# A change to a kernel

A Trainium2 kernel in raw Bass. Each change is traced through the code before it is run; then its result is given, and at the end why.

## The inputs

The reference program's inputs, by name, type and shape:

~~~text
x: float32 [1, 2048, 256]
ctx_1024: float32 [1, 1601, 256]
mask_BxSxS2_ik0: int32 [1, 2048, 1601]
g_xattn: float32 [2]
g_ffn: float32 [2]
L0_xattn_wq: float32 [256, 256]
L0_xattn_bq: float32 [256]
L0_xattn_wk: float32 [256, 256]
L0_xattn_bk: float32 [256]
L0_xattn_wv: float32 [256, 256]
L0_xattn_bv: float32 [256]
L0_xattn_wo: float32 [256, 256]
L0_xattn_bo: float32 [256]
L0_ffn_w1s: float32 [256, 1024]
L0_ffn_w2s: float32 [256, 1024]
L0_ffn_w3s: float32 [1024, 256]
L0_ffn_W1: float32 [8, 256, 1024]
L0_ffn_W2: float32 [8, 256, 1024]
L0_ffn_W3: float32 [8, 1024, 256]
L0_ffn_Wg: float32 [256, 8]
L1_xattn_wq: float32 [256, 256]
L1_xattn_bq: float32 [256]
L1_xattn_wk: float32 [256, 256]
L1_xattn_bk: float32 [256]
L1_xattn_wv: float32 [256, 256]
L1_xattn_bv: float32 [256]
L1_xattn_wo: float32 [256, 256]
L1_xattn_bo: float32 [256]
L1_ffn_W_gate_router: float32 [256, 8]
L1_ffn_expert_bias: float32 [8]
L1_ffn_Wg: float32 [8, 256, 192]
L1_ffn_Wu: float32 [8, 256, 192]
L1_ffn_Wd: float32 [8, 192, 256]
L1_ffn_Wg_s: float32 [256, 192]
L1_ffn_Wu_s: float32 [256, 192]
L1_ffn_Wd_s: float32 [192, 256]
~~~

## The kernel

This version passes the check below. Parts that the changes do not touch are left out, as marked.

~~~python
from contextlib import ExitStack
# ... lines 2 to 7 stand in the diff
ACT = mybir.ActivationFunctionType
AX = mybir.AxisListType
P = 128
T = 2048
D = 256
S = 1601
H = 16
DK = D // H
DB = D // P
QT = T // P
KT = -(-S // P)
# ... lines 19 to 28 stand in the diff
E = 8
RING = 3
# ... lines 31 to 36 stand in the diff
            eng.wait_ge(sem, value)
    else:
        eng.wait_ge(sem, value)
        if apart:
            eng.nop(nofuse=True)
class Scope:
    used = []
    def __init__(self, nc, ctx, stage):
        self.nc, self.ctx, self.stage = nc, ctx, stage
    def sb(self, name, shape, dt):
        return self.ctx.enter_context(self.nc.sbuf_tensor(f"{self.stage}_{name}", shape, dt))
    def ps(self, name, shape, dt):
        return self.ctx.enter_context(self.nc.psum_tensor(f"{self.stage}_{name}", shape, dt))
    def sem(self, name):
        made = self.ctx.enter_context(self.nc.semaphore(f"{self.stage}_{name}"))
        Scope.used.append(made.num)
        return made
def clear_semaphores(nc):
# ... lines 55 to 62 left out
    with nc.Block() as block:
        @block.gpsimd
# ... lines 65 to 75 stand in the diff
            pool.memset(const["ident"][:, :], 0.0).then_inc(filled, 1)
            pool.memset(const["ident_bf"][:, :], 0.0).then_inc(filled, 1)
            for n, m in enumerate((const["ident"], const["ident_bf"])):
                pool.wait_ge(filled, n + 1)
                pool.affine_select(out=m[:, :], in_=m[:, :], compare_op=ALU.not_equal, fill=1.0, base=0,
                                   pattern=[[-1, P]], channel_multiplier=1).then_inc(made, 1)
            pool.memset(const["ones"][:, :], 1.0).then_inc(filled, 1)
            pool.memset(const["zeros"][:, :], 0.0).then_inc(made, 1)
            pool.memset(const["earlier"][:, :], 1.0).then_inc(filled, 1)
            pool.wait_ge(filled, 4)
            pool.affine_select(out=const["earlier"][:, :], in_=const["earlier"][:, :], compare_op=ALU.is_gt, fill=0.0,
                               base=0, pattern=[[1, P]], channel_multiplier=-1).then_inc(made, 1)
            pool.wait_ge(made, 4)
            for n in range(const["number"].shape[1]):
                pool.memset(const["number"][:, n:n + 1], float(n)).then_inc(made, 1)
        @block.sync
        def _(sp):
# ... lines 93 to 98 stand in the diff
            act.activation(const["gates"][:, :], raw[:, :], ACT.Tanh).then_inc(gated, 1)
def prepare_context(nc, io, const, scratch, mask_q, unseen, x_now, stats):
    with ExitStack() as ctx:
        sc = Scope(nc, ctx, "ctx")
        order = "kvqo"
        names = [f"L{l}_xattn_w{w}" for w in order for l in range(2)]
        NW, WR, LOADS, VR = len(names), 4, 4, 2
# ... lines 106 to 108 left out
        c_t = sc.sb("c_t", [P, DB, S], F32)
        wk_t = sc.sb("wk_t", [P, 2, DB, D], F32)
# ... lines 111 to 118 stand in the diff
        ones = sc.sb("ones", [P, 1], BF16)
        bank = [sc.ps(f"bank{n}", [P, CH], F32) for n in range(4)]
        w_in = [sc.sem(f"w_in_{w}") for w in order]
        b_in, bv_in = sc.sem("b_in"), sc.sem("bv_in")
        c_in = [sc.sem(f"c_in{n}") for n in range(LOADS)]
        turned, copied = sc.sem("turned"), sc.sem("copied")
        b_turned, b_copied = sc.sem("b_turned"), sc.sem("b_copied")
        c_turned, c_copied = sc.sem("c_turned"), sc.sem("c_copied")
        k_ready, k_copied = sc.sem("k_ready"), sc.sem("k_copied")
        v_ready, v_added = sc.sem("v_ready"), sc.sem("v_added")
        v_stored = [sc.sem(f"v_stored{n}") for n in range(VR)]
        split = sc.sem("split")
        x_in, counted = sc.sem("x_in"), sc.sem("counted")
        k_stored = [sc.sem(f"k_stored{b}") for b in range(DB)]
# ... lines 133 to 137 left out
        chunks = [(l, b, c) for l, b in units for c in range(len(PIECES))]
        per = -(-(KT - 1) // LOADS)
        @block.gpsimd
        def _(pool):
# ... lines 142 to 144 left out
            for t in range(1, QT):
                pool.wait_ge(made, t + 1)
                pool.wait_ge(merged, t)
                pool.tensor_tensor(tile_sum[:, :], tile_sum[:, :], mask_q[:, t], ALU.add).then_inc(merged, 1)
        @block.sync
        def _(sp):
            def load_mask(t):
                if t >= 2:
                    sp.wait_ge(made, t - 1)
                sp.dma_start(raw[:, t % 2], io["mask_BxSxS2_ik0"][0, t * P:(t + 1) * P, :]).then_inc(landed[t % 2], 16)
            def load_weights(first, end):
                for n in range(first, end):
                    if n >= WR:
                        sp.wait_ge(turned, n - WR + 1)
# ... lines 159 to 162 left out
            load_mask(1)
            for n, (l, b) in enumerate(units):
# ... lines 165 to 171 stand in the diff
                    sp.dma_start(x_now[:, :, :], io["x"][0].rearrange("(t p) d -> p t d", p=P)).then_inc(x_in, 16)
            for kt in range(KT):
                kn = keys_of(kt)
                sp.wait_ge(v_added, kt + 1)
                sp.dma_start(scratch["v"][:, kt * P:kt * P + kn, :].rearrange("l p d -> p l d"), v_out[0:kn, kt % VR])\
# ... lines 177 to 181 left out
            for b in range(DB):
                sp.wait_ge(k_stored[b], 16 * 2 * PART)
        @block.tensor
        def _(pe):
            def turn_weight(n):
# ... lines 187 to 193 left out
                last.then_inc(turned, 1)
            for kt in range(KT):
                load = min(kt // per, LOADS - 1)
                pe.wait_ge(c_in[load], 16 if load < LOADS - 1 else 32)
                if kt >= 2:
                    pe.wait_ge(c_copied, kt - 1)
                kn = keys_of(kt)
# ... lines 201 to 207 left out
                turn_weight(n)
            pe.wait_ge(copied, 4)
# ... lines 210 to 216 stand in the diff
                                     start=(db == 0), stop=(db == DB - 1))
                last.then_inc(k_ready, 1)
            for kt in range(KT):
                if kt >= 2:
                    pe.wait_ge(v_added, kt - 1)
                kn = keys_of(kt)
                for db in range(DB):
# ... lines 224 to 230 stand in the diff
            pe.wait_ge(b_copied, 1)
            pe.wait_ge(merged, QT)
            for kt in range(KT):
                kn = keys_of(kt)
                pe.matmul(unseen[0:kn, kt:kt + 1], tile_sum[:, kt * P:kt * P + kn], ones[:, :], start=True, stop=True)
        @block.scalar
        def _(act):
# ... lines 238 to 241 left out
            act.dma_start(c_nat[0:keys_of(KT - 1), KT - 1], io["ctx_1024"][0, (KT - 1) * P:S, :])\
                .then_inc(c_in[LOADS - 1], 16)
            for n, name in enumerate(["L0_xattn_bq", "L0_xattn_bk", "L1_xattn_bq", "L1_xattn_bk"]):
                act.dma_start(b_nat[DB * n:DB * n + DB, :], io[name].rearrange("(b p) -> b p", p=P)).then_inc(b_in, 16)
            for l in range(2):
                for dst, name in ((bv[:, l], f"L{l}_xattn_bv"), (const["bo"][:, l], f"L{l}_xattn_bo")):
                    act.dma_start(dst, io[name].rearrange("(a n) -> a n", a=1).broadcast_to([P, D])).then_inc(bv_in, 16)
            def copy_weight(n):
                w, l = divmod(n, 2)
                dst = (wk_t[:, l], wv_t[:, :, l], const["wq_t"][:, l], const["wo_t"][:, l])[w]
                act.wait_ge(turned, n + 1)
                act.activation(dst, bank[n % 2][:, :].rearrange("p (b d) -> p b d", b=DB), ACT.Copy).then_inc(copied, 1)
            act.wait_ge(b_turned, 1)
            act.activation(const["bqk"][:, :], unseen[:, 0:4 * DB], ACT.Copy).then_inc(b_copied, 1)
            for n in range(4):
                copy_weight(n)
            act.wait_ge(b_copied, 1)
            for n, (l, b, c) in enumerate(chunks):
# ... lines 260 to 268 stand in the diff
        def _(dve):
            def convert(t):
                dve.wait_ge(landed[t % 2], 16 * (t // 2 + 1))
                dve.tensor_scalar(mask_q[:, t], raw[:, t % 2], 0.0, NEG, ALU.is_equal, ALU.mult).then_inc(made, 1)
            for kt in range(KT):
                kn = keys_of(kt)
                dve.wait_ge(c_turned, kt + 1)
                dve.tensor_copy(c_t[:, :, kt * P:kt * P + kn],
                                bank[2 + kt % 2][:, 0:DB * P].rearrange("p (b k) -> p b k", b=DB)[:, :, 0:kn])\
                    .then_inc(c_copied, 1)
# ... lines 279 to 288 stand in the diff
                dve.wait_ge(v_ready, kt + 1)
                if kt >= VR:
                    dve.wait_ge(v_stored[kt % VR], 16 * (kt // VR))
                dve.tensor_tensor(v_out[0:kn, kt % VR].rearrange("p l d -> p (l d)"), bank[2 + kt % 2][0:kn, :],
                                  bv[0:kn].rearrange("p l d -> p (l d)"), ALU.add).then_inc(v_added, 1)
                if AHEAD * len(units) + kt < QT:
                    convert(AHEAD * len(units) + kt)
# ... lines 296 to 311 stand in the diff
        self.KT = -(-size // P)
        self.late = late
        self.maxima_at = maxima_at
        self.copy_at = late + 1
        self.sums_at = min(late + 2, self.KT - 1)
        assert sum(n for _, n in pieces) == size and self.KT % RING == 1
    def keys_of(self, kt):
        return min(P, self.S - kt * P)
    def slice(self, k0, size):
        return slice(k0, k0 + size) if isinstance(self.first, int) else bass.ds(self.first + k0, size)
# ... lines 322 to 339 left out
def find_window(dve, turned, choice, window, ends_turned, stepped):
    first, last, start, fits, room = (choice[:, n:n + 1] for n in range(5))
    dve.wait_ge(ends_turned, 1)
    dve.tensor_reduce(first, turned[:, 0], AX.X, ALU.min).then_inc(stepped, 1)
    dve.tensor_reduce(last, turned[:, 1], AX.X, ALU.max).then_inc(stepped, 1)
    dve.wait_ge(stepped, 2)
    dve.tensor_scalar(start, first, float(S - WINDOW), None, ALU.min).then_inc(stepped, 1)
# ... lines 347 to 353 left out
def prepare_mask(nc, const, keys, mask_all, mask_q, mask_k):
    with ExitStack() as ctx:
        sc = Scope(nc, ctx, f"mask{keys.KT}")
        KT = keys.KT
        FIRST = min(8, KT)
        turn = [sc.ps(f"turn{n}", [P, 2 * FIRST * P], BF16) for n in range(2)]
        cut, turned, copied = sc.sem("cut"), sc.sem("turned"), sc.sem("copied")
# ... lines 361 to 377 stand in the diff
                    kn = keys.keys_of(kt)
                    last = pe.transpose(turn[t % 2][0:kn, kt * P:(kt + 1) * P], mask_q[:, t, kt * P:kt * P + kn],
                                        const["ident_bf"][:, :])
                last.then_inc(turned, 1)
        @block.scalar
        def _(act):
            for t in range(QT):
                act.wait_ge(turned, t + 1)
                src = turn[t % 2][:, :].rearrange("p (k q) -> p k q", q=P)
                for p, a, b in runs:
                    act.activation(mask_k[0:p, a:b, t * P:(t + 1) * P], src[0:p, a:b], ACT.Copy).then_inc(copied, 1)
def normalise(nc, const, stage, x_in, stats, x_nt, x_n):
    with ExitStack() as ctx:
        sc = Scope(nc, ctx, stage)
# ... lines 392 to 395 left out
        bank = [sc.ps(f"bank{n}", [P, CH], F32) for n in range(4)]
        spread, stable, rooted, inverted = (sc.sem(n) for n in ("spread", "stable", "rooted", "inverted"))
        scaled, turned = sc.sem("scaled"), sc.sem("turned")
# ... lines 399 to 425 left out
        def _(pe):
            for n in range(QT // 2):
                if n >= 4:
                    pe.wait_ge(copied[n % 2], (n - 4) // 2 + 1)
                for t in (2 * n, 2 * n + 1):
                    pe.wait_ge(scaled, t + 1)
                    for b in range(DB):
                        last = pe.transpose(bank[n % 4][:, ((t % 2) * DB + b) * P:((t % 2) * DB + b + 1) * P],
                                            x_n[:, t, b * P:(b + 1) * P], const["ident"][:, :])
                last.then_inc(turned, 1)
def project_queries(nc, const, scratch, l, x_nt, unseen=None, window=None):
# ... lines 437 to 444 stand in the diff
        bias_ready, numbered, scored, stepped = (sc.sem(n) for n in ("bias_ready", "numbered", "scored", "stepped"))
        if unseen is not None:
# ... lines 447 to 449 left out
            turned = unseen[0:1, 2 * P:4 * P].rearrange("a (n p) -> a n p", p=P)
# ... lines 451 to 453 left out
        halves = [(b, c) for b in range(DB) for c in range(0, NC, 2)]
        scale = float(DK) ** -0.5
        @block.gpsimd
        def _(pool):
            if unseen is not None:
                pool.iota(key_int[:, :], pattern=[[P, KT]], base=0, channel_multiplier=1).then_inc(numbered, 1)
                pool.wait_ge(numbered, 1)
                pool.tensor_copy(key[:, :], key_int[:, :]).then_inc(numbered, 1)
        @block.tensor
# ... lines 463 to 469 stand in the diff
                last.then_inc(ready, 1)
            if unseen is not None:
# ... lines 472 to 476 left out
        def _(act):
            act.activation(bias[:, :], const["bqk"][:, 2 * l * DB:(2 * l + 1) * DB], ACT.Copy, scale=scale)\
                .then_inc(bias_ready, 1)
# ... lines 480 to 505 stand in the diff
    tail_rows = S - (KT - 1) * P
# ... lines 507 to 521 stand in the diff
        p_bank = [sc.ps(f"p_bank{n}", [P, CH], F32) for n in range(RING)]
        o_bank = sc.ps("o_bank", [P, CH], F32)
        stack_in = [sc.sem(f"stack_in{n}") for n in range(RING)]
        values_in = sc.sem("values_in")
# ... lines 526 to 536 stand in the diff
        pv_done = sc.sem("pv_done")
# ... lines 538 to 546 stand in the diff
        assert ENTRIES % RING == 0
        def entries(mx, tail, fresh):
            steps, n = [], 0
            for s in range(KT):
                now = list(range(cuts[s], cuts[s + 1])) if mx else []
                if fresh and s == keys.maxima_at[0]:
                    now.insert(keys.maxima_at[1] if mx else 0, "maxima")
                now += ["sums"] * (s == keys.sums_at and tail)
                steps.append([(what, n + k) for k, what in enumerate(now)])
                n += len(now)
            return steps, n
        def entries_before(i):
# ... lines 559 to 564 stand in the diff
            return p_bank[ring_of(i, n)]
        def iterations(eng, body):
            def once(i):
                body(i, i % RING, i < H, i >= 2, 1 <= i <= H)
# ... lines 569 to 579 left out
        def pv_step(i, slot, s, tail, fresh):
            if s <= LATE:
                return (i - 2, (slot - 2) % RING, KT - LATE + s - 1) if tail else None
            return (i - 1, (slot - 1) % RING, s - 1 - LATE) if fresh else None
        @block.sync
# ... lines 585 to 594 stand in the diff
                    sp.wait_ge(tail_zero, 1)
                sp.dma_start(values[0:keys_of(kt), kt], scratch["v"][l, keys.slice(kt * P, keys_of(kt)), :])\
# ... lines 597 to 607 stand in the diff
                    load(i + 1, (slot + 1) % RING)
            def loop_body(i, slot, mx, tail, fresh):
                body(i, slot, mx, tail, fresh)
# ... lines 611 to 619 left out
            for i in range(H - RING, H + 1):
                body(i, i % RING, True, True, True)
            sp.wait_ge(cleared, 16 * len(clears))
        @block.gpsimd
        def _(pool):
# ... lines 625 to 632 stand in the diff
            def body(i, slot, mx, tail, fresh):
                if mx:
                    if not isinstance(i, int) or i >= RING:
                        wait(pool, pv_done, (i - 2) * KT, apart=True)
                    pool.tensor_copy(v_st[:, slot, :, 0:DK], values[:, :, bass.ds(i * DK, DK)]).then_inc(v_ready, 1)
# ... lines 638 to 644 stand in the diff
                if what == "maxima":
                    wait(pe, max_ready, i)
                    last = pe.transpose(bank[0:QT, 0:P], row_max[:, (slot - 1) % RING, :], const["ident"][:, :])
                elif what == "sums":
                    wait(pe, o_copied, i - 1)
                    for b in range(NC):
# ... lines 651 to 673 stand in the diff
                if kt == 0:
                    wait(pe, v_ready, h + 1)
                    if not isinstance(h, int) or h >= 1:
                        wait(pe, o_copied, h)
                wait(pe, exp_done, h * (2 * KT) + (2 * kt + 2))
# ... lines 679 to 683 left out
            def body(i, slot, mx, tail, fresh):
                if mx:
                    wait(pe, stack_in[slot], (i - slot) * (16 * LOADS // RING) + 16 * LOADS)
# ... lines 687 to 713 stand in the diff
                        wait(act, pv_done, (i - 1) * KT)
                        if not isinstance(i, int) or i >= 3:
                            wait(act, entry_ready, entries_before(i - 1) + sums_at)
                        act.activation(o_sb[:, :], o_bank[:, :], ACT.Copy).then_inc(o_copied, 1)
                    if now:
                        h, hs, kt = now
                        kn = keys_of(kt)
                        if not isinstance(h, int) or KT * h + kt >= RING:
# ... lines 722 to 734 stand in the diff
                if masked:
                    dve.tensor_tensor_reduce(junk[:, ring_of(i, n), 0:kn], bank_of(i, n)[:, 0:kn],
                                             mask_q[:, t, k0:k0 + kn], 1.0, -3.0e38, ALU.add, ALU.max, dst)\
                        .then_inc(entry_done, 1)
                else:
                    dve.tensor_reduce(dst, bank_of(i, n)[:, 0:kn], AX.X, ALU.max).then_inc(entry_done, 1)
# ... lines 741 to 755 stand in the diff
                dve.reciprocal(inv_sum[:, slot], sums[:, :, :, DK]).then_inc(inverted, 1)
                wait(dve, inverted, i - 1, apart=True)
                out = attn[:, :, bass.ds((i - 2) * DK, DK)].rearrange("p (c b) d -> p b c d", b=NC)
                dve.tensor_tensor(out, sums[:, :, :, 0:DK], inv_sum[:, slot].unsqueeze(3).to_broadcast([P, NC, NC, DK]),
                                  ALU.mult).then_inc(entry_done, 1)
            def body(i, slot, mx, tail, fresh):
                listed, many = entries(mx, tail, fresh)
# ... lines 763 to 770 left out
                if mx:
                    wait(dve, entry_done, entries_before(i) + many)
                    dve.tensor_reduce(row_max[:, slot, :], piece_max[:, slot], AX.X, ALU.max).then_inc(max_ready, 1)
# ... lines 774 to 777 left out
def attend_masked(nc, const, scratch, everything, attn, row_max, mask_all, window):
# ... lines 779 to 781 left out
    with nc.If(fits == 1):
        enter_branch(nc)
        with ExitStack() as masks:
            keys = Keys(start, WINDOW, [(0, WINDOW)], 2, (0, 2))
            sm = Scope(nc, masks, "window")
            mask_q, mask_k = sm.sb("mask_q", [P, QT, keys.S], BF16), sm.sb("mask_k", [P, keys.KT, T], BF16)
            prepare_mask(nc, const, keys, mask_all, mask_q, mask_k)
# ... lines 789 to 799 stand in the diff
        sc = Scope(nc, ctx, f"out{l}")
        x_in = x_now if x_src is None else sc.sb("x_in", [P, QT, D], F32)
        a_t = sc.sb("a_t", [P, DB, T], F32)
# ... lines 803 to 807 left out
        marked, turned = sc.sem("marked"), sc.sem("turned")
        copied = sc.sem("copied")
        ready, with_bias, added, counted = sc.sem("ready"), sc.sem("with_bias"), sc.sem("added"), sc.sem("counted")
# ... lines 811 to 884 left out
def route_and_share(nc, io, const, scratch, m, x_nt, x_n, acc, place, weight, slot_expert, resident=None):
    l, F, FW, FT, NS, K = m.l, m.F, m.FW, m.FT, m.NS, m.K
    with ExitStack() as ctx:
        sc = Scope(nc, ctx, f"share{l}")
# ... lines 889 to 891 left out
        bias = sc.sb("bias", [P, E], F32)
# ... lines 893 to 898 left out
        sums = sc.sb("sums", [P, 2, QT, E], F32)
# ... lines 900 to 1003 left out
        def _(dve):
            step = [0]
# ... lines 1006 to 1040 left out
            def place_tokens():
# ... lines 1042 to 1045 left out
                while d < QT:
                    dst = sums[:, now]
# ... lines 1048 to 1055 left out
                while d < E:
                    dst = ends[:, k]
# ... lines 1058 to 1085 left out
def run_slots(nc, io, const, scratch, m, slot_expert):
# ... lines 1087 to 1089 left out
    with ExitStack() as ctx:
        sc = Scope(nc, ctx, f"slots{l}")
        w_up = sc.sb("w_up", [P, 2, 2, DB, F], F32)
        w_dn = sc.sb("w_dn", [FW, 2, FT, D], F32)
        rows = sc.sb("rows", [P, 2, D], F32)
# ... lines 1095 to 1292 left out
def run_resident_slots(nc, const, scratch, m, slot_expert, resident):
    l, F, FW, FT, NS = m.l, m.F, m.FW, m.FT, m.NS
    HEAD, GROUP = 5, 3
    with ExitStack() as ctx:
        sc = Scope(nc, ctx, f"slots{l}")
        rows = sc.sb("rows", [P, NS, D], F32)
# ... lines 1299 to 1437 left out
def collect(nc, const, scratch, m, acc, place, weight, x_now, stats, x_dst):
    l, K = m.l, m.K
    with ExitStack() as ctx:
        sc = Scope(nc, ctx, f"collect{l}")
        back = sc.sb("back", [P, K, QT, D], F32)
        summed, final, stored, counted = sc.sem("summed"), sc.sem("final"), sc.sem("stored"), sc.sem("counted")
# ... lines 1444 to 1455 left out
        def _(sp):
            if x_dst is not None:
                for n in range(4):
                    sp.wait_ge(final, 4 * (n + 1))
                    sp.dma_start(x_dst.rearrange("(t p) d -> p t d", p=P)[:, 4 * n:4 * n + 4],
                                 x_now[:, 4 * n:4 * n + 4]).then_inc(stored, 16)
                sp.wait_ge(stored, 64)
        @block.vector
        def _(dve):
            for t in range(QT):
                dve.wait_ge(gathered[t], 16 * K)
                for k in range(K):
                    if l == 0:
                        dve.tensor_tensor(acc[:, t], acc[:, t], back[:, k, t], ALU.add).then_inc(summed, 1)
                    else:
                        dve.scalar_tensor_tensor(out=acc[:, t], in0=back[:, k, t], scalar=weight[:, k, t:t + 1],
                                                 in1=acc[:, t], op0=ALU.mult, op1=ALU.add).then_inc(summed, 1)
                    dve.wait_ge(summed, K * t + k + 1)
                dve.scalar_tensor_tensor(out=x_now[:, t], in0=acc[:, t], scalar=const["gates"][:, 2 + l:3 + l],
                                         in1=x_now[:, t], op0=ALU.mult, op1=ALU.add).then_inc(final, 1)
                if x_dst is None:
                    dve.wait_ge(final, t + 1)
                    dve.bn_stats(stats[:, t], x_now[:, t]).then_inc(counted, 1)
# ... lines 1479 to 1486 stand in the diff
    }
    with ExitStack() as ctx:
        sc = Scope(nc, ctx, "keep")
        const = {
            "ident": sc.sb("ident", [P, P], F32), "ident_bf": sc.sb("ident_bf", [P, P], BF16),
            "number": sc.sb("number", [P, Moe(1).NS], F32),
            "ones": sc.sb("ones", [P, P], F32), "zeros": sc.sb("zeros", [P, D], F32),
# ... lines 1494 to 1497 left out
            "wq_t": sc.sb("wq_t", [P, 2, DB, D], F32), "wo_t": sc.sb("wo_t", [P, 2, DB, D], F32),
            "bqk": sc.sb("bqk", [P, 4 * DB], F32),
# ... lines 1500 to 1506 stand in the diff
                clear_semaphores(nc)
            with ExitStack() as part:
                layer = Scope(nc, part, f"keep_a{l}")
                mask_all = unseen = window = None
                if l == 0:
                    mask_all, window = layer.sb("mask_all", [P, QT, S], BF16), layer.sb("window", [1, 2], I32)
# ... lines 1513 to 1520 left out
                attn = layer.sb("attn", [P, QT, D], F32) if l else x_now
                row_max = layer.sb("row_max", [P, RING, QT], F32)
# ... lines 1523 to 1552 left out
def kernel(**inputs):
# ... lines 1554 to 1558 left out
    arrays, io = {}, {}
    for name in _INS:
        a = _np.ascontiguousarray(inputs[name])
        arrays[f"in_{name}_dram"] = a
        io[name] = nc.dram_tensor(f"in_{name}_dram", a.shape, _mybir.dt.from_np(a.dtype), kind="ExternalInput").ap()
# ... lines 1564 to 1568 left out
~~~

## The check

Each version is built for the chip and then run in the instruction-level simulator with its race detector on. The run must end, and the outputs must be finite and agree with the reference within bounds. A version can fail by a data race, a semaphore race, a deadlock, NaN or inf, wrong values, a read of memory that it has not written, or a refusal by the build. The simulator fills memory that was never written with NaN and refuses most reads of bytes that still belong to an earlier tile. The race detector takes semaphore waits and drains, with what follows from them, as order. Queue order serves between TensorE's matmuls and transposes, except in the row-tile case below; on another engine it does not order a compute instruction's write after an earlier compute instruction's read, whatever the distance. It also counts as data races, when nothing orders them, two engines on one PSUM bank and 32-partition quadrant, reads included; two matmuls from different row tiles of one tiling mode into one bank and quadrant; and two Pool instructions in which different Q7 cores both read or both write the same 16 partitions, the cores being counted from each operand's start partition. A wait on an engine's compute instruction covers its earlier compute instructions. Most reads of SBUF or PSUM bytes last written under another tensor's name are refused, padding included.

## Change 1, to the kernel above

~~~diff
--- before.py
+++ after.py
@@ -2,6 +2,7 @@
 import concourse.bass as bass
 from concourse import mybir
 F32 = mybir.dt.float32
+F32R = mybir.dt.float32r
 BF16 = mybir.dt.bfloat16
 I32 = mybir.dt.int32
 ALU = mybir.AluOpType
@@ -19,10 +20,11 @@
 CH = 512
 NC = T // CH
 HALF = 1024
-PART = 3
-ROWS = 6 * DK
+PART = 2
+ROWS = 3 * DK
 AUG = ROWS + PART
-PIECES = [(0, 401), (401, 400), (801, 400), (1201, 400)]
+SIDE = P // 2
+PIECES = [(0, 402), (402, 400), (802, 400), (1202, 399)]
 VW = 32
 NEG = -float(2 ** 100)
 WINDOW = CH
@@ -31,6 +33,8 @@
 assert sum(n for _, n in PIECES) == S
 def keys_of(kt):
     return min(P, S - kt * P)
+def even(n):
+    return n + n % 2
 def wait(eng, sem, value, apart=False):
     if isinstance(value, int):
         if value > 0:
@@ -65,11 +69,12 @@
         def _(pool):
             for first, end in runs:
                 pool.sem_clear(range(first, end))
-def make_constants(nc, io, const):
+def make_constants(nc, io, const, scratch):
     with ExitStack() as ctx:
         sc = Scope(nc, ctx, "const")
         filled, made, gates_in, gated = sc.sem("filled"), sc.sem("made"), sc.sem("gates_in"), sc.sem("gated")
         raw = sc.sb("raw_gates", [P, 4], F32)
+        ones_stored = sc.sem("ones_stored")
         block = ctx.enter_context(nc.Block())
         @block.gpsimd
         def _(pool):
@@ -93,6 +98,10 @@
             for n, g in enumerate(("g_xattn", "g_ffn")):
                 sp.dma_start(raw[:, 2 * n:2 * n + 2],
                              io[g].rearrange("(a n) -> a n", a=1).broadcast_to([P, 2])).then_inc(gates_in, 16)
+            sp.wait_ge(filled, 4)
+            sp.dma_start(scratch["ones"].rearrange("r (a q) -> (r a) q", q=P), const["ones"][0:PART * (KT + 1), :])\
+                .then_inc(ones_stored, 16)
+            sp.wait_ge(ones_stored, 16)
         @block.scalar
         def _(act):
             act.wait_ge(gates_in, 32)
@@ -111,8 +120,7 @@
         wv_t = sc.sb("wv_t", [P, DB, 2, D], F32)
         bv = sc.sb("bv", [P, 2, D], F32)
         k_full = sc.sb("k_full", [P, DB, S], F32)
-        k_rest = sc.sb("k_rest", [P, S], F32)
-        k_part = sc.sb("k_part", [P, PART, DB, S], BF16)
+        k_part = sc.sb("k_part", [P, PART, DB, S], F32)
         v_out = sc.sb("v_out", [P, VR, 2, D], F32)
         raw = sc.sb("raw", [P, 2, S], I32)
         tile_sum = sc.sb("tile_sum", [P, S], BF16)
@@ -165,7 +173,10 @@
                 for t in range(2 + AHEAD * n, 2 + AHEAD * (n + 1)):
                     load_mask(t)
                 for part in range(PART):
-                    sp.wait_ge(split, 5 * n + (1, 3, 5)[part])
+                    if part == 0:
+                        sp.wait_ge(k_copied, 2 * len(PIECES) * (n + 1))
+                    else:
+                        sp.wait_ge(split, n + 1)
                     sp.dma_start(scratch["k"][l, part, b * P:(b + 1) * P, :], k_part[:, part, b]).then_inc(k_stored[b], 16)
                 if n == 0:
                     load_weights(WR, NW)
@@ -210,7 +221,7 @@
             pe.wait_ge(c_copied, KT)
             for n, (l, b, c) in enumerate(chunks):
                 if n >= 2:
-                    pe.wait_ge(k_copied, n - 1)
+                    pe.wait_ge(k_copied, 2 * (n - 1))
                 k0, kn = PIECES[c]
                 for db in range(DB):
                     last = pe.matmul(bank[n % 2][:, 0:kn], wk_t[:, l, db, b * P:(b + 1) * P], c_t[:, db, k0:k0 + kn],
@@ -224,7 +235,7 @@
                     last = pe.matmul(bank[2 + kt % 2][0:kn, :], c_t[:, db, kt * P:kt * P + kn],
                                      wv_t[:, db].rearrange("p l d -> p (l d)"), start=(db == 0), stop=(db == DB - 1))
                 last.then_inc(v_ready, 1)
-            pe.wait_ge(k_copied, len(chunks))
+            pe.wait_ge(k_copied, 2 * len(chunks))
             for n in range(4, NW):
                 turn_weight(n)
             pe.wait_ge(one_made, 1)
@@ -260,9 +271,12 @@
                 k0, kn = PIECES[c]
                 act.wait_ge(k_ready, n + 1)
                 if c == 0 and l == 1:
-                    act.wait_ge(split, 5 * b + 2)
-                act.activation(k_full[:, b, k0:k0 + kn], bank[n % 2][:, 0:kn], ACT.Identity,
-                               bias=const["bqk"][:, (2 * l + 1) * DB + b:(2 * l + 1) * DB + b + 1]).then_inc(k_copied, 1)
+                    act.wait_ge(split, b + 1)
+                    act.wait_ge(k_stored[b], 16 * PART)
+                for dst in (k_full[:, b], k_part[:, 0, b].bitcast(F32R)):
+                    act.activation(dst[:, k0:k0 + kn], bank[n % 2][:, 0:kn], ACT.Identity,
+                                   bias=const["bqk"][:, (2 * l + 1) * DB + b:(2 * l + 1) * DB + b + 1])\
+                        .then_inc(k_copied, 1)
             for n in range(4, NW):
                 copy_weight(n)
         @block.vector
@@ -279,10 +293,11 @@
             for n, (l, b) in enumerate(units):
                 for t in range(AHEAD * n, AHEAD * (n + 1)):
                     convert(t)
-                dve.wait_ge(k_copied, len(PIECES) * (n + 1))
+                dve.wait_ge(k_copied, 2 * len(PIECES) * (n + 1))
                 if l:
                     dve.wait_ge(k_stored[b], 16 * PART)
-                split_parts(dve, k_full[:, b], k_rest[:, :], [k_part[:, part, b] for part in range(PART)], split, 5 * n)
+                dve.tensor_tensor(k_part[:, 1, b].bitcast(F32R), k_full[:, b], k_part[:, 0, b], ALU.subtract)\
+                    .then_inc(split, 1)
             dve.wait_ge(bv_in, 64)
             for kt in range(KT):
                 kn = keys_of(kt)
@@ -296,16 +311,6 @@
             dve.wait_ge(x_in, 16)
             for t in range(QT):
                 dve.bn_stats(stats[:, t], x_now[:, t]).then_inc(counted, 1)
-def split_parts(dve, full, rest, parts, split, base):
-    dve.tensor_copy(parts[0], full).then_inc(split, 1)
-    dve.wait_ge(split, base + 1)
-    dve.tensor_tensor(rest, full, parts[0], ALU.subtract).then_inc(split, 1)
-    dve.wait_ge(split, base + 2)
-    dve.tensor_copy(parts[1], rest).then_inc(split, 1)
-    dve.wait_ge(split, base + 3)
-    dve.tensor_tensor(rest, rest, parts[1], ALU.subtract).then_inc(split, 1)
-    dve.wait_ge(split, base + 4)
-    dve.tensor_copy(parts[2], rest).then_inc(split, 1)
 class Keys:
     def __init__(self, first, size, pieces, late, maxima_at):
         self.first, self.S, self.pieces = first, size, pieces
@@ -361,17 +366,14 @@
         block = ctx.enter_context(nc.Block())
         kl = keys.keys_of(KT - 1)
         runs = [(p, a, b) for p, a, b in ((P, 0, min(FIRST, KT - 1)), (P, FIRST, KT - 1), (kl, KT - 1, KT)) if a < b]
-        whole = mask_q is mask_all
         @block.vector
         def _(dve):
-            if not whole:
-                for t in range(QT):
-                    dve.tensor_copy(mask_q[:, t], mask_all[:, t, keys.slice(0, keys.S)]).then_inc(cut, 1)
+            for t in range(QT):
+                dve.tensor_copy(mask_q[:, t], mask_all[:, t, keys.slice(0, keys.S)]).then_inc(cut, 1)
         @block.tensor
         def _(pe):
             for t in range(QT):
-                if not whole:
-                    pe.wait_ge(cut, t + 1)
+                pe.wait_ge(cut, t + 1)
                 if t >= 2:
                     pe.wait_ge(copied, len(runs) * (t - 1))
                 for kt in range(KT):
@@ -437,8 +439,7 @@
     with ExitStack() as ctx:
         sc = Scope(nc, ctx, f"q{l}")
         full = sc.sb("full", [P, DB, T], F32)
-        rest = sc.sb("rest", [P, DB, T], F32)
-        part = sc.sb("part", [P, PART, DB, T], BF16)
+        part = sc.sb("part", [P, PART, DB, T], F32)
         bias = sc.sb("bias", [P, DB], F32)
         bank = [sc.ps(f"bank{n}", [P, CH], F32) for n in range(4)]
         ready, added, split, stored = sc.sem("ready"), sc.sem("added"), sc.sem("split"), sc.sem("stored")
@@ -463,7 +464,7 @@
         def _(pe):
             for n, (b, c) in enumerate(tiles):
                 if n >= 4:
-                    pe.wait_ge(added, n - 3)
+                    pe.wait_ge(added, 2 * (n - 3))
                 for db in range(DB):
                     last = pe.matmul(bank[n % 4][:, :], const["wq_t"][:, l, db, b * P:(b + 1) * P],
                                      x_nt[:, db, c * CH:(c + 1) * CH], start=(db == 0), stop=(db == DB - 1))
@@ -480,26 +481,30 @@
             act.wait_ge(bias_ready, 1)
             for n, (b, c) in enumerate(tiles):
                 act.wait_ge(ready, n + 1)
-                act.activation(full[:, b, c * CH:(c + 1) * CH], bank[n % 4][:, :], ACT.Identity, bias=bias[:, b:b + 1],
-                               scale=scale).then_inc(added, 1)
+                for dst in (full[:, b], part[:, 0, b].bitcast(F32R)):
+                    act.activation(dst[:, c * CH:(c + 1) * CH], bank[n % 4][:, :], ACT.Identity, bias=bias[:, b:b + 1],
+                                   scale=scale).then_inc(added, 1)
         @block.vector
         def _(dve):
             if unseen is not None:
                 find_ends(dve, unseen, key, score, ends, numbered, scored)
             for n, (b, c) in enumerate(halves):
                 at = slice(c * CH, (c + 2) * CH)
-                dve.wait_ge(added, 2 * (n + 1))
-                split_parts(dve, full[:, b, at], rest[:, b, at], [part[:, k, b, at] for k in range(PART)], split, 5 * n)
+                dve.wait_ge(added, 4 * (n + 1))
+                dve.tensor_tensor(part[:, 1, b, at].bitcast(F32R), full[:, b, at], part[:, 0, b, at], ALU.subtract)\
+                    .then_inc(split, 1)
             if unseen is not None:
                 find_window(dve, turned, choice, window, ends_turned, stepped)
         @block.sync
         def _(sp):
             for n, (b, c) in enumerate(halves):
                 at = slice(c * CH, (c + 2) * CH)
-                for k in range(PART):
-                    sp.wait_ge(split, 5 * n + (1, 3, 5)[k])
-                    sp.dma_start(scratch["q"][k, b * P:(b + 1) * P, at], part[:, k, b, at]).then_inc(stored, 16)
-            sp.wait_ge(stored, 16 * len(halves) * PART)
+                sp.wait_ge(added, 4 * (n + 1))
+                for k in range(2):
+                    sp.dma_start(scratch["q"][k, b * P:(b + 1) * P, at], part[:, 0, b, at]).then_inc(stored, 16)
+                sp.wait_ge(split, n + 1)
+                sp.dma_start(scratch["q"][2, b * P:(b + 1) * P, at], part[:, 1, b, at]).then_inc(stored, 16)
+            sp.wait_ge(stored, 16 * len(halves) * 3)
 def attend(nc, const, scratch, l, keys, attn, row_max, mask_q=None, mask_k=None):
     masked = mask_q is not None
     S, KT, LATE, PIECES, NP, keys_of = keys.S, keys.KT, keys.late, keys.pieces, len(keys.pieces), keys.keys_of
@@ -507,15 +512,15 @@
     NS = Moe(l).NS
     with ExitStack() as ctx:
         sc = Scope(nc, ctx, f"attend{l}_{KT}")
-        k_st = sc.sb("k_st", [AUG, RING, S], BF16)
-        q_st = sc.sb("q_st", [AUG, RING, T], BF16)
+        SP = even(S)
+        k_st = sc.sb("k_st", [P, RING, SP], F32)
+        q_st = sc.sb("q_st", [P, RING, HALF], F32)
         values = sc.sb("values", [P, KT, D], F32)
         v_st = sc.sb("v_st", [P, RING, KT, VW], F32)
         probs = sc.sb("probs", [P, RING, T], F32)
         piece_max = sc.sb("piece_max", [P, RING, QT, NP], F32)
         junk = sc.sb("junk", [P, RING, PIECES[0][1]], BF16)
-        m_rest = sc.sb("m_rest", [QT, P], F32)
-        m_part = sc.sb("m_part", [QT, RING, PART, P], BF16)
+        m_part = sc.sb("m_part", [QT, RING, PART, P], F32)
         o_sb = sc.sb("o_sb", [P, CH], F32)
         inv_sum = sc.sb("inv_sum", [P, RING, NC, NC], F32)
         s_bank = [sc.ps(f"s_bank{n}", [P, HALF], F32) for n in range(2)]
@@ -526,11 +531,12 @@
         cleared = sc.sem("cleared")
         tail_zero = sc.sem("tail_zero")
         fixed = sc.sem("fixed")
+        ones_in = sc.sem("ones_in")
         v_ready = sc.sem("v_ready")
         entry_ready = sc.sem("entry_ready")
         entry_done = sc.sem("entry_done")
         max_ready = sc.sem("max_ready")
-        max_split = sc.sem("max_split")
+        max_high = sc.sem("max_high")
         max_in = sc.sem("max_in")
         score_ready = sc.sem("score_ready")
         exp_done = sc.sem("exp_done")
@@ -538,9 +544,7 @@
         o_copied = sc.sem("o_copied")
         inverted = sc.sem("inverted")
         block = ctx.enter_context(nc.Block())
-        LOADS = 9
-        GROUPS_K = [(0, 3), (3, 2), (5, 1)]
-        GROUPS_Q = [(0, 0), (1, 0), (2, 0), (3, 1), (4, 1), (5, 2)]
+        LOADS = 6
         PER = QT * NP
         cuts = [PER * s // KT for s in range(KT + 1)]
         ENTRIES = PER + 2
@@ -559,6 +563,12 @@
             if isinstance(i, int) and i < 2:
                 return PER * i
             return i * ENTRIES - 3 if not isinstance(i, int) or i <= H else H * ENTRIES - 1
+        def number_of(entry, *heads):
+            return next(n for step in entries(*heads)[0] for what, n in step if what == entry)
+        def tile_of(what):
+            pair, side = divmod(what, 2)
+            t, c = divmod(pair, NP)
+            return side * (QT // 2) + t, c
         def ring_of(i, n):
             return ((entries_before(i) if isinstance(i, int) else 0) + n) % RING
         def bank_of(i, n):
@@ -585,10 +595,13 @@
         def _(sp):
             def load(h, slot):
                 ch = bass.ds(h * DK, DK)
-                for g, n in GROUPS_K:
-                    sp.dma_start(k_st[g * DK:(g + n) * DK, slot], scratch["k"][l, 0:n, ch, keys.slice(0, S)]).then_inc(stack_in[slot], 16)
-                for g, n in GROUPS_Q:
-                    sp.dma_start(q_st[g * DK:(g + 1) * DK, slot], scratch["q"][n, ch, :]).then_inc(stack_in[slot], 16)
+                for a in range(2):
+                    at = a * SIDE
+                    sp.dma_start(q_st[at:at + ROWS, slot], scratch["q"][:, ch, a * HALF:(a + 1) * HALF])\
+                        .then_inc(stack_in[slot], 16)
+                    for g, n in ((0, 2), (2, 1)):
+                        sp.dma_start(k_st[at + g * DK:at + (g + n) * DK, slot, 0:S],
+                                     scratch["k"][l, 0:n, ch, keys.slice(0, S)]).then_inc(stack_in[slot], 16)
             load(0, 0)
             for kt in range(KT):
                 if kt == KT - 1 and tail_rows < P:
@@ -597,11 +610,13 @@
                     .then_inc(values_in, 16)
             def body(i, slot, mx, tail, fresh):
                 if fresh:
-                    wait(sp, max_split, i * 3)
+                    wait(sp, entry_done, entries_before(i) + number_of("maxima", not isinstance(i, int) or i < H, tail, fresh) + 1)
                     prev = (slot - 1) % RING
-                    for n in range(PART):
-                        sp.dma_start(q_st[ROWS + n:ROWS + n + 1, prev].rearrange("a (t q) -> a t q", q=P),
-                                     m_part[:, prev, n, :]).then_inc(max_in, 16)
+                    for a in range(2):
+                        for n in range(PART):
+                            at = a * SIDE + ROWS + n
+                            sp.dma_start(q_st[at:at + 1, prev].rearrange("a (t q) -> a t q", q=P),
+                                         m_part[a * QT // 2:(a + 1) * QT // 2, prev, n, :]).then_inc(max_in, 16)
                 if not isinstance(i, int) or i + 1 < H:
                     if tail:
                         wait(sp, score_ready, (i - 1) * (2 * KT), apart=True)
@@ -625,8 +640,8 @@
             if tail_rows < P:
                 pool.memset(values[:, KT - 1], 0.0).then_inc(tail_zero, 1)
                 pool.wait_ge(tail_zero, 1)
-            pool.memset(k_st[ROWS:AUG, :, :], 1.0).then_inc(fixed, 1)
-            pool.wait_ge(fixed, 1)
+            if SP > S:
+                pool.memset(k_st[:, :, S:SP], 0.0).then_inc(fixed, 1)
             pool.memset(v_st[:, :, :, DK:DK + 1], 1.0).then_inc(fixed, 1)
             pool.memset(v_st[:, :, :, DK + 1:VW], 0.0).then_inc(fixed, 1)
             pool.wait_ge(values_in, 16 * KT)
@@ -638,7 +653,8 @@
             iterations(pool, body)
         @block.tensor
         def _(pe):
-            pe.wait_ge(fixed, 3)
+            pe.wait_ge(fixed, 2 + (SP > S))
+            pe.wait_ge(ones_in, 16 * 2 * RING)
             def entry(i, slot, what, n):
                 wait(pe, entry_done, entries_before(i) + (n - RING + 1))
                 bank = bank_of(i, n)
@@ -651,23 +667,45 @@
                         last = pe.transpose(bank[:, b * P:(b + 1) * P], o_sb[:, b * P:(b + 1) * P],
                                             const["ident"][:, :])
                 else:
-                    t, c = divmod(what, NP)
+                    t, c = tile_of(what)
                     k0, kn = PIECES[c]
-                    last = pe.matmul(bank[:, 0:kn], q_st[0:ROWS, slot, t * P:(t + 1) * P],
-                                     k_st[0:ROWS, slot, k0:k0 + kn], start=True, stop=True)
+                    a, t = divmod(t, QT // 2)
+                    rows = slice(a * SIDE, a * SIDE + ROWS)
+                    last = pe.matmul(bank[:, 0:even(kn)], q_st[rows, slot, t * P:(t + 1) * P].bitcast(F32R),
+                                     k_st[rows, slot, k0:k0 + even(kn)].bitcast(F32R), start=True, stop=True)
                 last.then_inc(entry_ready, 1)
+            def products(hs, kt, half, start, stop):
+                kn = keys_of(kt)
+                for a in range(2):
+                    rows = slice(a * SIDE, a * SIDE + AUG)
+                    last = pe.matmul(s_bank[half][0:kn, a * CH:(a + 1) * CH],
+                                     k_st[rows, hs, kt * P:kt * P + kn].bitcast(F32R),
+                                     q_st[rows, hs, half * CH:(half + 1) * CH].bitcast(F32R), start=start, stop=stop)
+                return last
+            def masks(kt, half, start, stop):
+                kn = keys_of(kt)
+                for a in range(2):
+                    q0 = a * HALF + half * CH
+                    if mask_k is not None:
+                        last = pe.matmul(s_bank[half][0:kn, a * CH:(a + 1) * CH], const["ident_bf"][0:kn, 0:kn],
+                                         mask_k[0:kn, kt, q0:q0 + CH], start=start, stop=stop)
+                        continue
+                    for j in range(CH // P):
+                        last = pe.matmul(s_bank[half][0:kn, a * CH + j * P:a * CH + (j + 1) * P],
+                                         mask_q[:, q0 // P + j, kt * P:kt * P + kn], const["ident_bf"][:, :],
+                                         start=start and j == 0, stop=stop)
+                return last
             def scores(h, hs, kt, half):
-                kn = keys_of(kt)
                 if not isinstance(h, int) or 2 * (KT * h + kt) + half >= 2:
-                    wait(pe, exp_done, h * (2 * KT) + (2 * kt + half - 1))
-                for c in range(2):
-                    q0 = half * HALF + c * CH
-                    out = s_bank[half][0:kn, c * CH:(c + 1) * CH]
-                    last = pe.matmul(out, k_st[:, hs, kt * P:kt * P + kn], q_st[:, hs, q0:q0 + CH],
-                                     start=True, stop=not masked)
-                    if masked:
-                        last = pe.matmul(out, const["ident_bf"][0:kn, 0:kn], mask_k[0:kn, kt, q0:q0 + CH],
-                                         start=False, stop=True)
+                    wait(pe, exp_done, h * (2 * KT) + (2 * kt + half - 1), apart=True)
+                if not masked:
+                    last = products(hs, kt, half, True, True)
+                elif half == 0:
+                    products(hs, kt, half, True, False)
+                    last = masks(kt, half, False, True)
+                else:
+                    masks(kt, half, True, False)
+                    last = products(hs, kt, half, False, True)
                 last.then_inc(score_ready, 1)
             def times_values(h, hs, kt):
                 kn = keys_of(kt)
@@ -687,27 +725,33 @@
                 listed, _ = entries(mx, tail, fresh)
                 for s in range(KT):
                     now, before = score_step(i, slot, s, tail, fresh), pv_step(i, slot, s, tail, fresh)
+                    if masked:
+                        for what, n in listed[s][0:2]:
+                            entry(i, slot, what, n)
                     if now and now[2] == 0:
-                        wait(pe, max_in, i * (16 * PART))
+                        wait(pe, max_in, i * (16 * 2 * PART))
                     if now:
                         scores(*now, 0)
-                    for what, n in listed[s][0:2]:
-                        entry(i, slot, what, n)
+                    if not masked:
+                        for what, n in listed[s][0:2]:
+                            entry(i, slot, what, n)
                     if now:
                         scores(*now, 1)
-                    for what, n in listed[s][2:3]:
+                    for what, n in listed[s][2:4]:
                         entry(i, slot, what, n)
                     if before:
                         times_values(*before)
-                    for what, n in listed[s][3:]:
+                    for what, n in listed[s][4:]:
                         entry(i, slot, what, n)
             iterations(pe, body)
-        def number_of_sums(*heads):
-            return next(n for step in entries(*heads)[0] for what, n in step if what == "sums") + 1
         @block.scalar
         def _(act):
+            for a in range(2):
+                for n in range(RING):
+                    act.dma_start(k_st[a * SIDE + ROWS:a * SIDE + AUG, n, 0:S], scratch["ones"][:, 0:S])\
+                        .then_inc(ones_in, 16)
             def body(i, slot, mx, tail, fresh):
-                sums_at = number_of_sums(not isinstance(i, int) or i <= H, True, True)
+                sums_at = number_of("sums", not isinstance(i, int) or i <= H, True, True) + 1
                 for s in range(KT):
                     now = score_step(i, slot, s, tail, fresh)
                     if s == keys.copy_at and tail:
@@ -722,13 +766,14 @@
                             wait(act, pv_done, h * KT + (kt - 2))
                         for half in range(2):
                             wait(act, score_ready, h * (2 * KT) + (2 * kt + half + 1))
-                            act.activation(probs[0:kn, (kt + hs) % RING, half * HALF:(half + 1) * HALF],
-                                           s_bank[half][0:kn, :], ACT.Exp).then_inc(exp_done, 1)
+                            out = probs[0:kn, (kt + hs) % RING].rearrange("p (a c q) -> p a c q", a=2, c=2)
+                            act.activation(out[:, :, half], s_bank[half][0:kn, :].rearrange("p (a q) -> p a q", a=2),
+                                           ACT.Exp).then_inc(exp_done, 1)
             iterations(act, body)
         @block.vector
         def _(dve):
             def piece(i, slot, what, n):
-                t, c = divmod(what, NP)
+                t, c = tile_of(what)
                 k0, kn = PIECES[c]
                 dst = piece_max[:, slot, t, c:c + 1]
                 wait(dve, entry_ready, entries_before(i) + (n + 1), apart=masked)
@@ -741,15 +786,10 @@
             def split_max(i, prev, n):
                 wait(dve, entry_ready, entries_before(i) + (n + 1))
                 turned = bank_of(i, n)[0:QT, 0:P]
-                dve.tensor_scalar(m_part[:, prev, 0], turned, -1.0, None, ALU.mult).then_inc(max_split, 1)
-                wait(dve, max_split, (i - 1) * 3 + 1)
-                dve.scalar_tensor_tensor(out=m_rest[:, :], in0=turned, scalar=-1.0, in1=m_part[:, prev, 0],
-                                         op0=ALU.mult, op1=ALU.subtract).then_inc(max_split, 1)
-                wait(dve, max_split, (i - 1) * 3 + 2)
-                dve.tensor_copy(m_part[:, prev, 1], m_rest[:, :]).then_inc(entry_done, 1)
-                wait(dve, entry_done, entries_before(i) + (n + 1))
-                dve.tensor_tensor(m_part[:, prev, 2], m_rest[:, :], m_part[:, prev, 1], ALU.subtract)\
-                    .then_inc(max_split, 1)
+                dve.tensor_scalar(m_part[:, prev, 0].bitcast(F32R), turned, -1.0, None, ALU.mult).then_inc(max_high, 1)
+                wait(dve, max_high, i)
+                dve.scalar_tensor_tensor(out=m_part[:, prev, 1].bitcast(F32R), in0=turned, scalar=-1.0,
+                                         in1=m_part[:, prev, 0], op0=ALU.mult, op1=ALU.subtract).then_inc(entry_done, 1)
             def norm(i, slot, n):
                 wait(dve, entry_ready, entries_before(i) + (n + 1))
                 sums = bank_of(i, n)[:, :].rearrange("p (b c v) -> p b c v", b=NC, v=VW)
@@ -789,11 +829,7 @@
             attend(nc, const, scratch, 0, keys, attn, row_max, mask_q, mask_k)
     with nc.Else():
         enter_branch(nc)
-        with ExitStack() as masks:
-            sm = Scope(nc, masks, "everything")
-            mask_k = sm.sb("mask_k", [P, KT, T], BF16)
-            prepare_mask(nc, const, everything, mask_all, mask_all, mask_k)
-            attend(nc, const, scratch, 0, everything, attn, row_max, mask_all, mask_k)
+        attend(nc, const, scratch, 0, everything, attn, row_max, mask_all)
     clear_semaphores(nc)
 def project_out(nc, const, l, attn, row_max, x_src, x_now, stats):
     with ExitStack() as ctx:
@@ -1479,8 +1515,9 @@
 def flamingo_kernel(nc, io, out):
     Scope.used.clear()
     scratch = {
-        "k": nc.dram_tensor("k_parts", [2, PART, D, S], BF16, kind="Internal").ap(),
-        "q": nc.dram_tensor("q_parts", [PART, D, T], BF16, kind="Internal").ap(),
+        "k": nc.dram_tensor("k_parts", [2, PART, D, S], F32, kind="Internal").ap(),
+        "q": nc.dram_tensor("q_parts", [3, D, T], F32, kind="Internal").ap(),
+        "ones": nc.dram_tensor("ones_rows", [PART, (KT + 1) * P], F32, kind="Internal").ap(),
         "v": nc.dram_tensor("v_rows", [2, S, D], F32, kind="Internal").ap(),
         "sorted": [nc.dram_tensor(f"sorted{l}", [Moe(l).NS * P, D], F32, kind="Internal").ap() for l in range(2)],
         "back": [nc.dram_tensor(f"back{l}", [Moe(l).NS * P, D], F32, kind="Internal").ap() for l in range(2)],
@@ -1500,7 +1537,7 @@
             "bo": sc.sb("bo", [P, 2, D], F32),
         }
         x_now, stats = sc.sb("x_now", [P, QT, D], F32), sc.sb("stats", [P, QT, 6], F32)
-        make_constants(nc, io, const)
+        make_constants(nc, io, const, scratch)
         everything = Keys(0, S, PIECES, 4, (1, 2))
         for l in range(2):
             if l:
~~~

### Trace

1. Hunks in order.
 - F32R is added; PART 3→2, ROWS 96→48, AUG 50, SIDE 64, PIECES 402/400/400/399, and `even`.
 - make_constants stores `ones` to DRAM with `ones_stored`.
 - prepare_context makes `k_part` F32, drops `k_rest`, and moves the counts of `k_copied` and `split`.
 - `split_parts` goes, and prepare_mask loses `whole`.
 - project_queries gets an F32 `part` and doubled `added`.
 - attend gets `k_st`/`q_st` on two partition sides, `ones_in`, `max_high`, LOADS 6, `tile_of`, `number_of`, new loads, max DMAs and pad memset, row-tiled matmuls, the mask through `mask_q`, a new entry order and a regrouped exp.
 - attend_masked drops the large `mask_k`; scratch shapes change.

2. Ones in DRAM. The Pool increments `filled` for ident, ident_bf, ones and earlier, so `sp.wait_ge(filled, 4)` follows the ones memset. The tensor is [2, 14·128]; `(r a) q` gives 28 rows, equal to `const["ones"][0:28, :]`. `sp.wait_ge(ones_stored, 16)` closes the write before the block ends, and attend reads 0:S with S at most 1601 of 1792.

3. K projection counts. Each chunk now gives two increments. PE chunk n reuses bank n%2 after `2 * (n - 1)`, which is both copies of chunk n-2: chunk 2 waits for 2, chunk 15 for 28. DVE and SP for unit 0 wait for 8, for unit 3 for 32.

4. Does ACT overwrite unit (0,b) too soon? At (1,0) it waits for `split` 1 (the subtract has read k_full and k_part[0]) and `k_stored[0]` 32 (both part DMAs landed). At (1,1) it is split 2 and `k_stored[1]` 32. Later increments on `k_stored[0]` and `k_stored[1]` come only after this write, so neither value can be reached by other DMAs. The DVE overwrite of part 1 waits for the same store. The final SP wait is 16·2·2 = 64, matching four stores per b.

5. Can those waits lock? SP stores unit 0 before `load_weights(4, 8)`, whose largest printed demand is turned ≥ 4, met by the first four weights. ACT at chunk 8 needs units 0's stores, which depend on chunks 0 to 3 only. No cycle forms.

6. project_queries. Tiles give 2 each; half n waits for 4(n+1), last 16. PE tile 4 waits for 2, both readers of bank 0. SP stores part 0 twice and part 1 once per half: 4·3·16 = 192, the waited number. Scratch q becomes hi, hi, lo; the k stack is hi, lo, hi by `((0, 2), (2, 1))`. The products are hi·hi, hi·lo, lo·hi, so accuracy is close to the three-part form.

7. Removed waits. prepare_mask's `whole` arm served only the branch that no longer calls it; the window branch always cut. The Pool's `wait_ge(fixed, 1)` separated a memset starting at partition 96 from ones starting at 0. The new pad memset starts at 0, so each Q7 core keeps its own partitions.

8. First writes of k_st. Rows 0:48 and 64:112, columns 0:S, come from loads; 48:50 and 112:114 from the ACT DMAs; column 1601 from the memset. Does the last piece read NaN? It reads 1202:1602, and column 1601 is zero under k_st's name; PE waits `fixed` 2 + 1 and `ones_in` 96 = 16·2·3. DVE reads 399 columns. In the window, SP = S = 512, fixed 2. Rows 50:64 are never read because `rows` spans 50. Loads never cover the ones rows, so they survive slot reuse.

9. Load counts. Per head: two sides, one q plus two k DMAs, 6·16 = 96. Head 0 slot 0 waits 96; head 3 waits 3·32 + 96 = 192. The reload of slot (i+1)%3, head i-2's, follows score_ready (i-1)·2KT, thus all scores of head i-2.

10. Max rows. SP waits for the maxima entry in `entry_done`. i = 1: PER plus the index plus 1. At i = H, mx is false and `number_of` gets `i < H` false, so numbering matches the list. DVE increments `max_high` once per head, waits for i, and only then issues the second part carrying `entry_done`; both parts precede SP's DMA. Four DMAs, 64 per head, equal `i * (16 * 2 * PART)`. Rows `m_part[8a:8a+8]` are tiles of queries a·1024 onward, agreeing with `tile_of` (t = side·8 + pair//NP).

11. Is there a row-tile conflict? Products for a = 0 and 1 use row groups at 0 and 64. HALF is 1024 fp32, two banks, and `a * CH` puts each side in its own bank. The Trainium skill's PSUM page says different row tiles must not write one bank and quadrant together; here each score bank always has the same side. Entries alternate sides, n and n+1 in different p_banks; n+3 reuses the bank from the other side only after `entry_done` for n, which followed `entry_ready`. That semaphore chain orders the two. Mask matmuls use the 128-row mode (K = 128 in both mask forms: window kn is 128, and the mask_q form contracts over queries), not another row tile of the 64-row mode.

12. Accumulation in the mask_q form. Half 0: products start each bank, masks add. Half 1: j = 0 starts and clears the bank; j = 1..3 write columns whose bits are clear and overwrite; the products then add with start false. By the PSUM page those bits behave exactly so. kn = 65 in the tail is the same output range for both. A fully masked row gives 2^100 - 2^100 = 0 in either order.

13. Exp mapping. Score column a·512+q of half maps to query a·1024 + half·512 + q; `"p (a c q)"` with `[:, :, half]` writes that place. times_values then sees natural order.

14. Entry order deadlock? The first two masked entries of each step now precede its scores. In the window with i = H, step 3's list is only "sums", issued before step 3's scores; it needs `o_copied` i-1. Head i-2's last value step is at s = LATE = 2, and ACT copies at step 3 before that step's exp. Its remaining `entry_ready` demand belongs to iteration i-1. It proceeds. Slices 0:2, 2:4, 4: cover every entry once, in order; the maxima at index 2 come two or more steps before the first kt 0 score.

15. Space. k_st grows 9606→19224 bytes and q_st stays 12288; the full masked branch loses 13·2048·2 = 53248. k_part grows 6404 and k_rest's 6404 go; the q stage shrinks by 8 KiB. No limit comes closer than layer 0's former peak, as far as the printed allocations show.

16. Legality. F32R operands are written through F32R bitcasts by ACT and DVE, then pass by DMA; ones and zeros are exact. Moving widths are even (402, 400, 512), and both operands of each product start at one partition, 0 or 64. The Trainium skill does not say what more the builder asks of float32r, which remains the main uncertainty.

17. Weighing. No fault survives. The riskiest new access is the pair of row-tiled matmuls sharing score and entry banks; `a * CH` closes the first and `wait(pe, entry_done, ...)` the second. The forecast is a pass, with a float32r build refusal as the likeliest miss.

Verdict before the run: it passes the check (chance of passing: 77 in 100).

### Result

The version passed the check.

## Why change 1 passed

A near version failed with a semaphore race:

~~~text
SemaphoreRace: Activation (I-529) waits for semaphore $164 ctx_k_stored0 >= 16, which can be met by SP (I-196) (incremented it to 16) and also by SP (I-198) (incremented it to 32): on hardware the wait may pass after either.
~~~

From that version to this one:

~~~diff
--- before.py
+++ after.py
@@ -273,5 +273,5 @@
                 if c == 0 and l == 1:
                     act.wait_ge(split, b + 1)
-                    act.wait_ge(k_stored[b], 16)
+                    act.wait_ge(k_stored[b], 16 * PART)
                 for dst in (k_full[:, b], k_part[:, 0, b].bitcast(F32R)):
                     act.activation(dst[:, k0:k0 + kn], bank[n % 2][:, 0:kn], ACT.Identity,
@@ -611,5 +611,5 @@
             def body(i, slot, mx, tail, fresh):
                 if fresh:
-                    wait(sp, entry_done, entries_before(i) + number_of("maxima", mx, tail, fresh) + 1)
+                    wait(sp, entry_done, entries_before(i) + number_of("maxima", not isinstance(i, int) or i < H, tail, fresh) + 1)
                     prev = (slot - 1) % RING
                     for a in range(2):
~~~

The tightest place is ACT's reuse of `k_part[:, 0, b]` for the second layer. Before the change ACT wrote only `k_full`, so a wait on `split` was enough. Now ACT also writes a buffer that SP stores to DRAM by DMA, and both parts' stores increment `k_stored[b]` by 16.

The line `act.wait_ge(k_stored[b], 16 * PART)` waits for 32, the sum of both stores, so it cannot be met before part 0's store is complete. The second layer's stores of that `b` start only after `k_copied` counts ACT's new writes, so nothing else can supply the 32.

The near version waited for 16. The message names ACT's wait `ctx_k_stored0 >= 16` and two SP increments, to 16 and to 32, that can meet it; the two are likely the stores of parts 0 and 1. The deciding rule comes from the message: of increments with no order between them, one and also another must not each be able to meet one wait. The Trainium skill's DMA page gives the reason: engines finish independently, so two DMAs in flight on one semaphore can fill the count before the first has landed. On a chip ACT could then overwrite part 0 while its store still reads it; not run.

The trace in hindsight. The forecast was right. Step 4 decided it: `k_stored[0]` 32 means both part DMAs landed, and later increments follow the new write. One statement is too wide: step 10's "At i = H, mx is false" holds for PE and DVE, while SP's own loop calls `body(i, i % RING, True, True, True)`. These recounted numbers stand: 28 rows, the wait for 192 on `stored` (12 stores of 16), 96 per head, 64 max increments and 53248 bytes. Step 14's lead of the maxima over the first score rests on the left-out `score_step`, and step 5 on the left-out `units`. The pass settles step 16's doubt about float32r for the build, and the row-tile question of step 11 for the race detector on the paths that ran.

To carry over. When a change lets an engine rewrite a buffer that several DMAs on one semaphore are storing, check that the new wait asks for the sum of all those DMAs and that the increments of later ones on it are ordered after the wait or after the increments it counts. A wait for one DMA's share can be met by another's increments when nothing orders them after the first's or after the wait.
